# A change to a kernel

A Trainium2 kernel in raw Bass. Each change is traced through the code before it is run; then its result is given, and at the end why.

## The inputs

From the reference program:

~~~python
kernel_name = 'mk_prb_d2_jaxref_r8_f5b2c4'
~~~

The reference program's inputs, by name, type and shape:

~~~text
L0_attn_x: float32 [16, 256, 128]
L0_attn_Wq: float32 [128, 128]
L0_attn_Wk: float32 [128, 128]
L0_attn_Wv: float32 [128, 128]
L0_attn_Wo: float32 [128, 128]
L0_ffn_Wg: float32 [128, 8]
L0_ffn_bg: float32 [8]
L0_ffn_W1: float32 [8, 128, 512]
L0_ffn_b1: float32 [8, 512]
L0_ffn_W2: float32 [8, 512, 128]
L0_ffn_b2: float32 [8, 128]
L1_attn_w_qkv: float32 [128, 384]
L1_attn_w_proj: float32 [128, 128]
L1_attn_b_proj: float32 [128]
L1_ffn_W_r: float32 [128, 128]
L1_ffn_W_k: float32 [128, 128]
L1_ffn_W_v: float32 [128, 128]
L1_ffn_mu_r: float32 [128]
L1_ffn_mu_k: float32 [128]
~~~

## The kernel

This version passes the check below. Parts that the changes do not touch are left out, as marked.

~~~python
import functools
from contextlib import ExitStack
import numpy as np
import concourse.bass as bass
from concourse import mybir
P = 128
D = 128
H, DH = 16, 8
B, T = 16, 256
TOK = B * T
NT = TOK // P
GT = 4
NG = NT // GT
NE, HID, TOPK = 8, 512, 2
NC = HID // P
NS = TOK * TOPK // P + NE - 1
EPS_LN, EPS_DEN, EPS_GATE = 1e-5, 1e-6, 1e-8
BIG = 3.0e38
BIASP, NBIAS = NE * D, NE * D + D
CONSTS = {}
_at = 0
for _name, _n in (("ident", P), ("head_mask", P + H), ("cos", 2 * DH), ("sin", 2 * DH), ("first", NE),
# ... lines 23 to 26 left out
NCONST, NKEPT = _at, CONSTS["ones"][0]
# ... lines 28 to 30 left out
    def put(name, a):
        lo, hi = CONSTS[name]
        c[:, lo:hi] = a
# ... lines 34 to 52 left out
def build(nc, x_in, Wq, Wk, Wv, Wo, Wg, bg, W1, b1, W2, b2, w_qkv, w_proj, b_proj, W_r, W_k, W_v,
          mu_r, mu_k, consts, out):
    f32, f32r, bf16, i32 = mybir.dt.float32, mybir.dt.float32r, mybir.dt.bfloat16, mybir.dt.int32
    ALU, ACT, AX = mybir.AluOpType, mybir.ActivationFunctionType, mybir.AxisListType
    ds = bass.ds
    st = ExitStack()
    def sbuf(name, shape, dt=f32):
        return st.enter_context(nc.sbuf_tensor(name, shape, dt))
    def sem(name):
        return st.enter_context(nc.semaphore(name))
    xn_dram = nc.dram_tensor("xn_rows", (TOK, D), f32, kind="Internal").ap()
    y_dram = nc.dram_tensor("expert_rows", (NS * P, D), f32, kind="Internal").ap()
    cst = sbuf("cst", [P, NKEPT])
    def const(name):
        lo, hi = CONSTS[name]
        return cst[:, lo:hi]
    def passing(name):
        lo, hi = CONSTS[name]
        return cq[:, lo - NKEPT:hi - NKEPT]
    ident = const("ident")
    x_sb = sbuf("x_sb", [P, NT, D])
    NB = 4
    xn = [sbuf(f"xn{p}", [P, GT, D]) for p in range(NB)]
    xT = [sbuf(f"xT{p}", [P, GT, P]) for p in range(2)]
    NQ = 3 * D + NE
    DA = D + H
    NW = 2 * D + DA
# ... lines 80 to 82 left out
    NX = 4
    w1 = [sbuf(f"w1_{n}", [P, HID]) for n in range(NX)]
    b1T = sbuf("b1T", [P, NE * NC])
    w2_sb = sbuf("w2_sb", [P, NE * NC, D])
# ... lines 87 to 96 left out
    bias3 = sbuf("bias3", [P, NBIAS], bf16)
    ones_bf = sbuf("ones_bf", [P, P], bf16)
# ... lines 99 to 131 left out
    slot_exp = sbuf("slot_exp", [1, NS], i32)
    slot_at = sbuf("slot_at", [1, NS], i32)
    slot_tok = sbuf("slot_tok", [P, NS], i32)
    AHEAD = 6
    xg = [sbuf(f"xg{n}", [P, D]) for n in range(NX)]
    ye = [sbuf(f"ye{n}", [P, D]) for n in range(NX)]
    xgT = [sbuf(f"xgT{n}", [P, P]) for n in range(2)]
    hidT = xT
    E9 = DH + 1
    HED = H * E9 * DH
# ... lines 142 to 144 left out
    def kept(r, p):
        return 2 if r else p
# ... lines 147 to 153 left out
    def routing(b, lo, n):
        return b[:, lo * NT * NE:(lo + n) * NT * NE]
# ... lines 156 to 167 left out
    def row(n):
        return r32[:, n, :]
    y_tok, yT0 = sbuf("y_tok", [P, 2 * D])[:, :], sbuf("yT0", [P, 2 * P])[:, :]
    ps_all = st.enter_context(nc.psum_tensor("banks", [P, 8 * 512], f32))
    ps = [ps_all[:, n * 512:(n + 1) * 512] for n in range(8)]
# ... lines 173 to 176 left out
    bias_in, bias_split, bias_rows = sem("bias_in"), sem("bias_split"), sem("bias_rows")
# ... lines 178 to 194 left out
    w2_in = sem("w2_in")
    xgT_ps, xgT_ready, up_ps, gelu_ready = sem("xgT_ps"), sem("xgT_ready"), sem("up_ps"), sem("gelu_ready")
    down_ps, ye_ready = sem("down_ps"), sem("ye_ready")
# ... lines 198 to 205 left out
    ITS = NG // 2
    def from_(g, n):
        return not isinstance(g, int) or g >= n
    def till(g, n):
        return not isinstance(g, int) or g <= n
    def moments(v, layer, g, n):
        for k in range(GT):
            last = nc.vector.bn_stats(stats[n][:, k, :], x_sb[:, ds(g * GT + k, 1), :])
        last.then_inc(ln_stats[layer], 1)
        v.wait_ge(ln_stats[layer], g + 1)
        for k in range(GT):
            last = nc.vector.bn_aggr(mv[n][:, k, :], stats[n][:, k, :])
        last.then_inc(ln_mv[layer], 1)
    def deviation(pool, layer, g, n):
        pool.wait_ge(ln_mv[layer], g + 1)
        nc.gpsimd.tensor_tensor(ve[n][:, :], mv[n][:, :, 1], eps4[:, :], ALU.add).then_inc(ve_ready[layer], 1)
        pool.wait_ge(ve_ready[layer], g + 1)
        nc.gpsimd.tensor_tensor(rstd[n][:, :], ve[n][:, :], mhalf[:, :], ALU.pow).then_inc(rstd_part[layer], 1)
        pool.wait_ge(rstd_part[layer], g + 1)
        nc.gpsimd.tensor_tensor(minus[n][:, :], mv[n][:, :, 0], rstd[n][:, :], ALU.mult).then_inc(shift_part[layer], 1)
        pool.wait_ge(shift_part[layer], g + 1)
        nc.gpsimd.tensor_tensor(shift[n][:, :], zero4[:, :], minus[n][:, :], ALU.subtract).then_inc(rstd_ready[layer], 1)
# ... lines 228 to 241 left out
    def keep_warm(n, bank=2):
        for _ in range(n):
            nc.tensor.matmul(ps[bank], zeros_bf[:, :], zeros_bf[:, :].unsqueeze(1).broadcast_to([P, 4, P]),
                             start=True, stop=True)
    def xT_tensor(pe, g, p):
        pe.wait_ge(xn_ready[0], g + 1)
        if from_(g, 2):
            pe.wait_ge(xT_ready, g - 1)
        for k in range(GT):
            last = nc.tensor.transpose(ps[p][:, k * P:(k + 1) * P], xn[g % NB][:, k, :], ident)
        last.then_inc(xT_ps, 1)
    NV = NQ - 2 * D
    def values1_tensor(pe, g, p):
        pe.wait_ge(xT_ready, g + 1)
        for h in range(2):
            if g:
                pe.wait_ge(v_raw, g * 2 + h - 1)
            for t in range(2):
                last = nc.tensor.matmul(ps[6 + h][:, t * NV:(t + 1) * NV], xT[p][:, 2 * h + t, :], w_in[:, 2 * D:NQ],
                                        start=True, stop=True)
            last.then_inc(v_ps, 1)
    def queries1_tensor(pe, g, h, p):
        if g:
            pe.wait_ge(rope_ready, g * 2 + h - 1)
        for t in range(2):
            last = nc.tensor.matmul(ps[4 + h][:, t * 2 * D:(t + 1) * 2 * D], xT[p][:, 2 * h + t, :], w_in[:, 0:2 * D],
                                    start=True, stop=True)
        last.then_inc(qk_ps, 1)
    def xT_scalar(act, g, p):
        act.wait_ge(xT_ps, g + 1)
        if from_(g, 2):
            act.wait_ge(qk_ps, (g - 1) * 2)
        nc.scalar.copy(xT[p][:, :, :].rearrange("p a b -> p (a b)"), ps[p]).then_inc(xT_ready, 1)
    def values1_scalar(act, g, h):
        act.wait_ge(v_ps, g * 2 + h + 1)
        nc.scalar.copy(qkv3[:, ds(g * GT + 2 * h, 2), 2 * D:NQ],
                       ps[6 + h][:, 0:2 * NV].rearrange("p (t c) -> p t c", t=2)).then_inc(v_raw, 1)
    def by_position(name):
        return const(name).rearrange("p (t d) -> p t d", d=DH).unsqueeze(2).broadcast_to([P, 2, 2 * H, DH])
    def rope_products(v, g, h):
        v.wait_ge(qk_ps, g * 2 + h + 1)
        raw = ps[4 + h].rearrange("p (t h d) -> p t h d", t=2, d=DH)
        for name, a in (("cos", qkv3), ("sin", qk_exp)):
            last = nc.vector.tensor_tensor(a[:, ds(g * GT + 2 * h, 2), 0:2 * D].rearrange("p t (h d) -> p t h d", d=DH),
                                           raw, by_position(name), ALU.mult)
        last.then_inc(rope_ready, 1)
    def split_biases(pool):
        pool.wait_ge(bias_in, 16 * 5)
        nc.gpsimd.tensor_copy(bias_part[:, 0, :], bias_sp[:, :]).then_inc(bias_split, 1)
        pool.wait_ge(bias_split, 1)
        nc.gpsimd.tensor_tensor(bias_rest[:, 0, :], bias_sp[:, :], bias_part[:, 0, :], ALU.subtract).then_inc(bias_split, 1)
        pool.wait_ge(bias_split, 2)
        nc.gpsimd.tensor_copy(bias_part[:, 1, :], bias_rest[:, 0, :]).then_inc(bias_split, 1)
        pool.wait_ge(bias_split, 3)
        nc.gpsimd.tensor_tensor(bias_rest[:, 1, :], bias_rest[:, 0, :], bias_part[:, 1, :], ALU.subtract).then_inc(bias_split, 1)
        pool.wait_ge(bias_split, 4)
        nc.gpsimd.tensor_copy(bias_part[:, 2, :], bias_rest[:, 1, :]).then_inc(bias_split, 1)
    def rope_terms(g, f):
        half = DH // 2
        q = qkv3[:, ds(g * GT, GT), 0:2 * D].rearrange("p t (h d) -> p t h d", d=DH)
        e = qk_exp[:, ds(g * GT, GT), :].rearrange("p t (h d) -> p t h d", d=DH)
        return q[:, :, :, f * half:(f + 1) * half], e[:, :, :, (1 - f) * half:(2 - f) * half]
    def rope_sum(pool, g):
        pool.wait_ge(rope_ready, g * 2 + 2)
        for f in range(2):
            a, b = rope_terms(g, f)
            last = nc.gpsimd.tensor_tensor(a, a, b, ALU.add)
        last.then_inc(rot_ready, 1)
    BY_VECTOR = (NG - 2, NG - 1)
    def rope_sum_vector(v, g, f):
        v.wait_ge(rope_ready, g * 2 + 2)
        a, b = rope_terms(g, f)
        nc.vector.tensor_tensor(a, a, b, ALU.add).then_inc(rot_last, 1)
    def exp_relu(act, g):
        if g in BY_VECTOR:
            act.wait_ge(rot_last, 2 * BY_VECTOR.index(g) + 2)
        else:
            act.wait_ge(rot_ready, g + 1)
        nc.scalar.activation(qk_exp[:, ds(g * GT, GT), :], qkv3[:, ds(g * GT, GT), 0:2 * D], ACT.Exp).then_inc(exp_part, 1)
        if g < NG - 1:
            relu(act, g)
    def relu(act, g):
        act.wait_ge(exp_part, g + 1)
        q = qkv3[:, ds(g * GT, GT), 0:2 * D]
        nc.scalar.activation(q, q, ACT.Relu).then_inc(phi_parts, 1)
    CHUNKS = ((0, NT),)
    NBLOCK = NT + NG
    BLOCKS = NBLOCK * NE
    by_group = ps[3][:, 0:BLOCKS].rearrange("p (g c) -> p g c", g=NG)
    tile_ranks, totals = by_group[:, :, 0:GT * NE], by_group[:, :, GT * NE:]
    def rank_tensor(pe, c):
# ... lines 333 to 335 left out
        if c == 0:
            pe.wait_ge(bias_zero, 1)
            nc.tensor.matmul(o, ones_bf[32:64, :], bias3[32:64, 0:BLOCKS], start=True, stop=False,
                             skip_group_check=True)
        for i in range(lo, hi):
            behind_it = i + i // GT + 1
            nc.tensor.matmul(o[:, behind_it * NE:], ones_bf[:, :],
                             m_bf[:, i, :].unsqueeze(1).broadcast_to([P, NBLOCK - behind_it, NE]),
                             start=False, stop=False, skip_group_check=True)
        nc.tensor.matmul(tile_ranks[:, lo // GT:hi // GT, :], tri_bf[:, :],
                         m_bf[:, lo:hi, :].rearrange("p (g i) e -> p g (i e)", i=GT),
                         start=False, stop=False, skip_group_check=True).then_inc(rank_ps, 1)
    def starts_tensor(pe):
        pe.wait_ge(starts_ready, 1)
        nc.tensor.matmul(ps[3][:, 0:BLOCKS], ones_bf[:, :], starts[:, :].unsqueeze(1).broadcast_to([P, NBLOCK, NE]),
                         start=False, stop=True, skip_group_check=True).then_inc(places_ps, 1)
    def turns_tensor(pe):
        pe.wait_ge(turn_key, 1)
        pe.wait_ge(v_raw, NG * 2)
        nc.tensor.matmul(ps[6][:, 0:NSP], ones_r[:, :].bitcast(f32), by_turn[:, 0, :], start=True, stop=True
                         ).then_inc(turn_keys, 1)
        keep_warm(6)
        pe.wait_ge(turn_ready, 1)
        pe.wait_ge(w_late_ready, 1)
        nc.tensor.matmul(ps[7][:, 0:NSP], row_mat[:, :], turn_hot[:, :], start=True, stop=True).then_inc(slots_ps, 1)
        nc.tensor.matmul(ps[1][0:1, 0:NSP], expert_bf[:, :], turn_hot[:, :], start=True, stop=True).then_inc(exp_ps, 1)
    READY_AT = (20, 25)
    SUMS_AT = tuple(1 + i * 33 // 16 + 2 * sum(i > n for n in READY_AT) for i in range(NT + 2))
    def gather(pool, j):
        n = j % NX
        if j >= NX:
            pool.wait_ge(xgT_ps, j - NX + 1)
        pool.indirect_dma_start(out=xg[n][:, :], out_offset=None, in_=xn_dram,
                                in_offset=bass.IndirectOffsetOnAxis(ap=slot_tok[:, j:j + 1], axis=0)
                                ).then_inc(xg_in[n], 16)
    def slots_till(g):
        return min((g + 1) * GT * TOPK + NE - 1, NS)
    def gather_y(pool, g, n):
        k, i = n // GT, g * GT + n % GT
        if n == 0:
            for m in range(NX):
                pool.wait_ge(ye_out[m], 16 * len(range(m, slots_till(g), NX)))
            pool.wait_ge(phi_ready, 2 * (g + 1))
        pool.indirect_dma_start(out=y_moe[:, i, k, :], out_offset=None, in_=y_dram,
                                in_offset=bass.IndirectOffsetOnAxis(ap=ranki[:, 0, k, i:i + 1], axis=0)
                                ).then_inc(y_in[g], 16)
    Y_SHARED, Y_LAST, Y_BEHIND = 5 * N8, 12, 4
    Y_AT = ([slots_till(0) + 2 + q * 6 // 5 for q in range(Y_SHARED)]
            + [NS - AHEAD + q // 2 for q in range(Y_LAST)])
    def gathers_y(pool, lo, n):
        for q in range(lo, min(lo + n, NG * N8)):
            gather_y(pool, q // N8, q % N8)
    def store(sp, base, s, at):
        j, n = slot(base, s), s % NX
        sp.wait_ge(ye_ready, j + 1)
        sp.dma_start(y_dram.rearrange("(s r) d -> s r d", r=P)[ds(at, 1), :, :].rearrange("a r d -> r (a d)"), ye[n][:, :]
                     ).then_inc(ye_out[n], 16)
    def slot(base, s):
        return base + s
    def load_w1(sp, base, s, e):
        j, n = slot(base, s), s % NX
        if from_(j, NX):
            sp.wait_ge(up_ps, j - NX + 1)
        sp.dma_start(w1[n][:, :], W1[ds(e, 1), :, :].rearrange("a f h -> f (a h)")).then_inc(w1_in[n], 16)
    def xg_transpose(pe, base, s):
        j, n = slot(base, s), s % NX
        pe.wait_ge(xg_in[n], (base // NX + s // NX + 1) * 16)
        if from_(j, 1):
            pe.wait_ge(xgT_ready, j)
        batches = sum(at + 2 < j for at in Y_STEP)
        if batches:
            pe.wait_ge(yT_ready, batches)
        nc.tensor.transpose(ps[6][:, 0:P], xg[n][:, :], ident).then_inc(xgT_ps, 1)
    def up(pe, base, s):
        j, p, n = slot(base, s), s % 2, s % NX
        pe.wait_ge(w1_in[n], (base // NX + s // NX + 1) * 16)
        pe.wait_ge(xgT_ready, j + 1)
        if from_(j, 2):
            pe.wait_ge(gelu_ready, j - 1)
        for c in range(NC):
            last = nc.tensor.matmul(ps[3 + p][:, c * P:(c + 1) * P], w1[n][:, c * P:(c + 1) * P], xgT[p][:, :],
                                    start=True, stop=True)
        last.then_inc(up_ps, 1)
    def down(pe, base, s, e):
        j, p = slot(base, s), s % 2
        pe.wait_ge(gelu_ready, j + 1)
        if from_(j, 1):
            pe.wait_ge(ye_ready, j)
        else:
            pe.wait_ge(w2_in, 16 * NE)
            pe.wait_ge(bias_rows, 16 * 6)
        y = ps[7][:, 0:D]
        nc.tensor.matmul(y, ones_bf[:, :], bias3[:, ds(e * D, D)], start=True, stop=False)
        for c in range(NC):
            last = nc.tensor.matmul(y, hidT[p][:, c, :], w2_sb[:, ds(e * NC + c, 1), :],
                                    start=False, stop=(c == NC - 1))
        last.then_inc(down_ps, 1)
    def xgT_copy(act, base, s):
        j, p = slot(base, s), s % 2
        act.wait_ge(xgT_ps, j + 1)
        if from_(j, 2):
            act.wait_ge(up_ps, j - 1)
        nc.scalar.copy(xgT[p][:, :], ps[6][:, 0:P]).then_inc(xgT_ready, 1)
    def gelu(act, base, s, e):
        j, p = slot(base, s), s % 2
        act.wait_ge(up_ps, j + 1)
        if from_(j, 2):
            act.wait_ge(down_ps, j - 1)
        for c in range(NC):
            last = nc.scalar.activation(hidT[p][:, c, :], ps[3 + p][:, c * P:(c + 1) * P], ACT.Gelu_apprx_tanh,
                                        bias=b1T[:, ds(e * NC + c, 1)])
        last.then_inc(gelu_ready, 1)
    def out_copy(act, base, s):
        j, n = slot(base, s), s % NX
        act.wait_ge(down_ps, j + 1)
        if from_(j, NX):
            act.wait_ge(ye_out[n], (base // NX + s // NX) * 16)
        nc.scalar.copy(ye[n][:, :], ps[7][:, 0:D]).then_inc(ye_ready, 1)
    def some(base, s):
        return not isinstance(base, int) or 0 <= base + s < NS
    def expert_tensor(pe, base, s, expert, between=None, batch=None):
        if base + s == -1:
            up(pe, base, s + 1)
        if some(base, s + 2):
            xg_transpose(pe, base, s + 2)
        if batch is not None:
            attn_transpose(pe, batch)
        if some(base, s + 1) and base + s != -1:
            up(pe, base, s + 1)
        e = expert(base + s) if some(base, s) else None
        if between:
            between()
        if some(base, s):
            down(pe, base, s, e)
    def expert_scalar(act, base, s, expert, between=None, batch=None):
        if batch is not None:
            act.wait_ge(yT_ps, batch + 1)
        if some(base, s + 2):
            xgT_copy(act, base, s + 2)
        if batch is not None:
            attn_yT(act, batch)
        if some(base, s + 1):
            gelu(act, base, s + 1, expert(base + (s + 1)))
        if between:
            between()
        if some(base, s):
            out_copy(act, base, s)
    def phi(v, b, p):
        v.wait_ge(phi_parts, b // 2 + 1)
        nc.vector.scalar_tensor_tensor(out=phib[p][:, :, :], in0=qk_exp[:, ds(b * 2, 2), :], scalar=1.0,
                                       in1=qkv3[:, ds(b * 2, 2), 0:2 * D], op0=ALU.min, op1=ALU.add).then_inc(phi_ready, 1)
    def outer_of(r):
        return outer[r].rearrange("p (h e d) -> p h e d", e=E9, d=DH)
    def attn_keys(act, b, r, p):
        act.wait_ge(phi_ready, b + 1)
        if b >= 1:
            act.wait_ge(high_ready, b * 2 - 1 + r)
            act.wait_ge(low_ready, b * 2 - 1 + r)
        nc.scalar.copy(outer_of(r)[:, :, DH, :], phib[p][:, r, D:2 * D].rearrange("p (h d) -> p h d", d=DH)
                       ).then_inc(den_ready, 1)
    def attn_outer(v, b, r, p):
        k = phib[p][:, r, D:2 * D].rearrange("p (h d) -> p h d", d=DH)
        vv = qkv3[:, ds(b * 2 + r, 1), 2 * D:3 * D].rearrange("p a (e h) -> p h (a e)", h=H)
        if from_(b, 1):
            v.wait_ge(high_ready, b * 2 - 1 + r)
            v.wait_ge(low_ready, b * 2 - 1 + r)
        if r == 0:
            v.wait_ge(phi_ready, b + 1)
        nc.vector.tensor_tensor(outer_of(r)[:, :, 0:DH, :],
                                k.unsqueeze(2).broadcast_to([P, H, DH, DH]),
                                vv.unsqueeze(3).broadcast_to([P, H, DH, DH]), ALU.mult).then_inc(outer_ready, 1)
    def attn_high(act, b, r, p):
        i = b * 2 + r
        act.wait_ge(outer_ready, i + 1)
        act.wait_ge(den_ready, i + 1)
        if from_(b, 2 - r):
            act.wait_ge(cum_ps, b * 2 - (0 if r else 2))
        nc.scalar.copy(high[kept(r, p)], outer[r]).then_inc(high_ready, 1)
    def attn_low(v, b, r, p):
        v.wait_ge(high_ready, b * 2 + r + 1)
        n = kept(r, p)
        nc.vector.tensor_tensor(low[n], outer[r], high[n].bitcast(f32), ALU.subtract).then_inc(low_ready, 1)
    HEADS = ((0, 5), (5, 10), (10, H))
    def attn_cumsum(pe, b, r, p):
# ... lines 520 to 522 left out
        pe.wait_ge(low_ready, i + 1)
        parts = [(tri_r, kept(r, p))] + ([(ones_r, kept(0, p))] if r else [])
        for n, (lo, hi) in enumerate(HEADS):
            cols = slice(lo * E9 * DH, hi * E9 * DH)
            o = ps[n][:, 0:(hi - lo) * E9 * DH]
            for m, (w, at) in enumerate(parts):
                nc.tensor.matmul(o, w[:, :], high[at][:, cols], start=(m == 0), stop=False)
                last = nc.tensor.matmul(o, w[:, :], low[at][:, cols], start=False, stop=(m == len(parts) - 1))
        last.then_inc(cum_ps, 1)
    def attn_apply(v, b, r, p):
        i = b * 2 + r
        v.wait_ge(cum_ps, i + 1)
        if from_(i, 1):
            v.wait_ge(sums_ready, i)
        q = phib[p][:, r, 0:D].rearrange("p (h d) -> p h d", d=DH)
        for n, (lo, hi) in enumerate(HEADS):
            last = nc.vector.tensor_tensor(
                cq4[:, lo:hi, :, :], ps[n][:, 0:(hi - lo) * E9 * DH].rearrange("p (h e d) -> p h e d", e=E9, d=DH),
                q[:, lo:hi, :].unsqueeze(2).broadcast_to([P, hi - lo, E9, DH]), ALU.mult)
        last.then_inc(cq_ready, 1)
    def attn_sums(v, i, r):
        v.wait_ge(cq_ready, i + 1)
        if i >= 2 and r == 0:
            v.wait_ge(y_ready, i // 2)
        nc.vector.tensor_reduce(sums[:, r, :, :], cq4, AX.X, ALU.add).then_inc(sums_ready, 1)
    def attn_reciprocal(v, b):
        v.wait_ge(sums_ready, 2 * b + 2)
        nc.vector.reciprocal(rden, sums[:, :, :, DH]).then_inc(rden_ready, 1)
    def attn_divide(v, b):
        v.wait_ge(rden_ready, b + 1)
        if from_(b, 1):
            v.wait_ge(yT_ps, b)
        nc.vector.scalar_tensor_tensor(out=y_tok.rearrange("p (t h e) -> p t h e", t=2, e=DH),
                                       in0=rden.unsqueeze(3).broadcast_to([P, 2, H, DH]), scalar=1.0 / EPS_DEN,
                                       in1=sums[:, :, :, 0:DH], op0=ALU.min, op1=ALU.mult).then_inc(y_ready, 1)
    Y_COLS = slice(P, 3 * P)
    def attn_transpose(pe, b):
        pe.wait_ge(y_ready, b + 1)
        for t in range(2):
            last = nc.tensor.transpose(ps[6][:, P + t * P:P + (t + 1) * P], y_tok[:, t * P:(t + 1) * P], ident)
        last.then_inc(yT_ps, 1)
    def attn_yT(act, b):
        act.wait_ge(yT_ps, b + 1)
        if from_(b, 1):
            act.wait_ge(o_ps, b)
        nc.scalar.copy(yT0, ps[6][:, Y_COLS]).then_inc(yT_ready, 1)
    def attn_tokens_bank(pe):
        nc.tensor.matmul(ps[5][:, 0:2 * D], zeros_bf[:, :], zeros_bf[:, :].unsqueeze(1).broadcast_to([P, 2, P]),
                         start=True, stop=False, skip_group_check=True).then_inc(tokens_bank, 1)
    def attn_tokens(act, b):
        if b == 0:
            act.wait_ge(tokens_bank, 1)
        else:
            act.wait_ge(x_attn, b)
        nc.scalar.copy(ps[5][:, 0:2 * D].rearrange("p (t c) -> p t c", t=2), x_sb[:, 2 * b:2 * b + 2, :]
                       ).then_inc(tokens_put, 1)
    def attn_project(pe, b):
        pe.wait_ge(tokens_put, b + 1)
        pe.wait_ge(yT_ready, b + 1)
        for t in range(2):
            last = nc.tensor.matmul(ps[5][:, t * D:(t + 1) * D], yT0[:, t * P:(t + 1) * P], wT[:, 0, :],
                                    start=False, stop=True, skip_group_check=True)
        last.then_inc(o_ps, 1)
    def attn_x(act, b):
        act.wait_ge(o_ps, b + 1)
        nc.scalar.copy(x_sb[:, 2 * b:2 * b + 2, :], ps[5][:, 0:2 * D].rearrange("p (t c) -> p t c", t=2)
                       ).then_inc(x_attn, 1)
    Y_STEP = [SUMS_AT[2 * b + 2] + 1 for b in range(B)]
    def steps(eng, expert_step, even, odd, first=None, second=None, third=None, last=None):
        for j in range(-2, SUMS_AT[-1] + 2):
            if first and j == SUMS_AT[0] - 2:
# ... lines 594 to 607 left out
    def view(n):
        at[0] += n
        return qkv[:, at[0] - n:at[0]]
    GP = GT * P
# ... lines 612 to 642 left out
    def x1_of(g):
        return x_sb[:, ds(g * GT, GT), :].rearrange("p a c -> p (a c)")
    def combine(v, g, lo=0, hi=GT):
        def part(n, k):
            i = g * GT + n
            return nc.vector.scalar_tensor_tensor(out=x_sb[:, i, :], in0=y_moe[:, i, k, :], scalar=sel[k][:, i:i + 1],
                                                  in1=x_sb[:, i, :], op0=ALU.mult, op1=ALU.add)
# ... lines 650 to 657 left out
    def x1_moments(v, g):
        v.wait_ge(x1_tile, (g + 1) * GT)
        moments(v, 1, g, g)
    def xT2_transpose(pe, g):
        pe.wait_ge(xn_ready[1], g + 1)
        if from_(g, 1):
            pe.wait_ge(xT2_ready, g)
        else:
            pe.wait_ge(cq_ready, NT)
        if from_(g, 3):
            pe.wait_ge(yT1_ready, g - 2)
        for n in range(GT):
            last = nc.tensor.transpose(ps[1][:, n * P:(n + 1) * P], xn[g % NB][:, n, :], ident)
        last.then_inc(xT2_ps, 1)
    def xT2_of(p):
        return xT2[p].rearrange("p (b t) -> p b t", t=T + 1)
    def xT2_copy(act, g, p):
        act.wait_ge(xT2_ps, g + 1)
        if from_(g, 2):
            act.wait_ge(q_ps, g - 1)
            act.wait_ge(mixed, g - 1)
        nc.scalar.copy(xT2_of(p)[:, :, 1:T + 1], ps[1].rearrange("p (b t) -> p b t", t=T)).then_inc(xT2_ready, 1)
    def mu_scalar(act, g, p):
        act.wait_ge(xT2_ready, g + 1)
        if from_(g, 2):
            act.wait_ge(kf_ps, g - 1)
        for m in range(2):
            last = nc.scalar.activation(mix_t[p][m].rearrange("p (b t) -> p b t", t=T), xT2_of(p)[:, :, 1:T + 1],
                                        ACT.Copy, scale=mu[:, m:m + 1])
        last.then_inc(mu_x, 1)
    def mix(v, g, p):
        v.wait_ge(mu_x, g + 1)
        for m in range(2):
            t = mix_t[p][m].rearrange("p (b t) -> p b t", t=T)
            last = nc.vector.scalar_tensor_tensor(out=t, in0=xT2_of(p)[:, :, 0:T], scalar=one_mu[:, m:m + 1],
                                                  in1=t, op0=ALU.mult, op1=ALU.add)
        last.then_inc(mixed, 1)
    def phi_k_vector(v, g):
        v.wait_ge(kparts, g + 1)
        if from_(g, 1):
            v.wait_ge(KV_ps, g)
        nc.vector.scalar_tensor_tensor(out=phi_k, in0=e_k, scalar=1.0, in1=r_k, op0=ALU.min, op1=ALU.add
                                       ).then_inc(phik_ready, 1)
    def phi_q_vector(v, g):
        v.wait_ge(qparts, g + 1)
        if from_(g, 1):
            v.wait_ge(nd_ps, g)
        nc.vector.scalar_tensor_tensor(out=phi_q, in0=e_q, scalar=1.0, in1=r_q, op0=ALU.min, op1=ALU.add
                                       ).then_inc(phiq_ready, 1)
    def square_keys(v, g):
        v.wait_ge(relu_ready, g + 1)
        if from_(g, 1):
            v.wait_ge(vf_ps, g)
        nc.vector.tensor_tensor(k_act, k_relu, k_relu, ALU.mult).then_inc(kact_ready, 1)
    def mask_KV(v, g):
        v.wait_ge(KV_ps, g + 1)
        if from_(g, 1):
            v.wait_ge(nd_ps, g)
        nc.vector.tensor_tensor(kvm, ps[0].rearrange("p (b c) -> p b c", b=2)[:, :, 0:DA],
                                const("head_mask").unsqueeze(1).broadcast_to([P, 2, DA]), ALU.mult
                                ).then_inc(KV_ready, 1)
    def divide(v, g):
        v.wait_ge(nd_ps, g + 1)
        nc.vector.reciprocal(rcp, nd_bank[:, :, D:DA]).then_inc(rcp_ready, 1)
        v.wait_ge(rcp_ready, g + 1)
        if from_(g, 1):
            v.wait_ge(yT1_ps, g)
        nc.vector.tensor_tensor(y1.rearrange("p (n h d) -> p n h d", h=H, d=DH),
                                nd_bank[:, :, 0:D].rearrange("p n (h d) -> p n h d", d=DH),
                                rcp.unsqueeze(3).broadcast_to([P, GT, H, DH]), ALU.mult).then_inc(y1_ready, 1)
    def ffn(v, g, p):
        v.wait_ge(vf_ps, g + 1)
        v.wait_ge(tanh_ready, g + 1)
        if from_(g, 2):
            v.wait_ge(out_done[p], g // 2 * 16)
        nc.vector.scalar_tensor_tensor(out=res[p], in0=tanh_r, scalar=1.0, in1=ps[5], op0=ALU.add, op1=ALU.mult
                                       ).then_inc(ffn_ready, 1)
    def add_x1(pool, g, p):
        pool.wait_ge(ffn_ready, g + 1)
        nc.gpsimd.tensor_tensor(res[p], res[p], x1_of(g), ALU.add).then_inc(rest_ready, 1)
    def finish(v, g, p):
        v.wait_ge(rest_ready, g + 1)
        v.wait_ge(pr_ps, g + 1)
        nc.vector.tensor_tensor(res[p], ps[4], res[p], ALU.add).then_inc(res_ready, 1)
    def k_scalar(act, g):
        act.wait_ge(kv_ps, g + 1)
        if from_(g, 1):
            act.wait_ge(phik_ready, g)
            act.wait_ge(KV_ps, g)
        nc.scalar.activation(e_k.rearrange("p (n c) -> p n c", c=D), kv_bank[:, :, 0:D], ACT.Exp)
        nc.scalar.activation(r_k.rearrange("p (n c) -> p n c", c=D), kv_bank[:, :, 0:D], ACT.Relu).then_inc(kparts, 1)
        nc.scalar.copy(v_aug[:, :, 0:D], kv_bank[:, :, D:2 * D]).then_inc(v_ready, 1)
    def q_scalar(act, g):
        act.wait_ge(q_ps, g + 1)
        if from_(g, 1):
            act.wait_ge(phiq_ready, g)
        nc.scalar.activation(e_q, ps[7], ACT.Exp)
        nc.scalar.activation(r_q, ps[7], ACT.Relu).then_inc(qparts, 1)
    def yT1_copy(act, g):
        act.wait_ge(yT1_ps, g + 1)
        if from_(g, 1):
            act.wait_ge(pr_ps, g)
        nc.scalar.copy(yT1, ps[1]).then_inc(yT1_ready, 1)
    def keys_scalar(act, g):
        act.wait_ge(kf_ps, g + 1)
        if from_(g, 1):
            act.wait_ge(kact_ready, g)
        nc.scalar.activation(k_relu, ps[5], ACT.Relu).then_inc(relu_ready, 1)
    def gate_scalar(act, g):
        act.wait_ge(r_ps, g + 1)
        if from_(g, 1):
            act.wait_ge(ffn_ready, g)
        nc.scalar.activation(tanh_r, ps[4], ACT.Tanh, scale=0.5).then_inc(tanh_ready, 1)
    def kv_tensor(pe, g, p):
        pe.wait_ge(xT2_ready, g + 1)
        if from_(g, 1):
            pe.wait_ge(v_ready, g)
        else:
            pe.wait_ge(gelu_ready, NS)
            pe.wait_ge(cq_ready, NT)
        for n in range(GT):
            last = nc.tensor.matmul(kv_bank[:, n, :], xT2_of(p)[:, n // 2, 1 + (n % 2) * P:1 + (n % 2) * P + P],
                                    wqkv2[:, D:3 * D], start=True, stop=True)
        last.then_inc(kv_ps, 1)
    def q_tensor(pe, g, p):
        if from_(g, 1):
            pe.wait_ge(y1_ready, g)
        else:
            pe.wait_ge(ye_ready, NS)
            pe.wait_ge(xgT_ready, NS)
        nc.tensor.matmul(ps[7], wqkv2[:, 0:D], xT2_of(p)[:, :, 1:T + 1], start=True, stop=True).then_inc(q_ps, 1)
    def y1_transpose(pe, g):
        pe.wait_ge(y1_ready, g + 1)
        pe.wait_ge(xT2_ready, min(g + 3, NG) if isinstance(g, int) else g + 3)
        for n in range(GT):
            last = nc.tensor.transpose(ps[1][:, n * P:(n + 1) * P], y1[:, n * P:(n + 1) * P], ident)
        last.then_inc(yT1_ps, 1)
    def gates_tensor(pe, g, p):
        pe.wait_ge(mixed, g + 1)
        if from_(g, 1):
            pe.wait_ge(tanh_ready, g)
        if from_(g, 2):
            pe.wait_ge(res_ready, g - 1)
        for n in range(GT):
            last = nc.tensor.matmul(ps[4][:, n * P:(n + 1) * P], mix_t[p][0][:, n * P:(n + 1) * P], wT[:, 1, :],
                                    start=True, stop=True)
        last.then_inc(r_ps, 1)
    def keys_tensor(pe, g, p):
        if from_(g, 1):
            pe.wait_ge(ffn_ready, g)
        else:
            pe.wait_ge(x_attn, B)
        nc.tensor.matmul(ps[5], wT[:, 2, :], mix_t[p][1], start=True, stop=True).then_inc(kf_ps, 1)
    def project2_tensor(pe, g):
        pe.wait_ge(yT1_ready, g + 1)
        pe.wait_ge(tanh_ready, min(g + 2, NG) if isinstance(g, int) else g + 2)
        nc.tensor.matmul(ps[4], ones_bf[:, :], bias3[:, BIASP:BIASP + D].unsqueeze(1).broadcast_to([P, GT, D]),
                         start=True, stop=False, skip_group_check=True)
        for n in range(GT):
            last = nc.tensor.matmul(ps[4][:, n * P:(n + 1) * P], yT1[:, n * P:(n + 1) * P], wproj[:, :],
                                    start=False, stop=(n == GT - 1), skip_group_check=True)
        last.then_inc(pr_ps, 1)
    def KV_tensor(pe, g):
        pe.wait_ge(phik_ready, g + 1)
        pe.wait_ge(v_ready, g + 1)
        if from_(g, 1):
            pe.wait_ge(KV_ready, g)
        for b in range(2):
            for r in range(2):
                n = 2 * b + r
                last = nc.tensor.matmul(ps[0][:, b * 256:b * 256 + DA], phi_k[:, n * D:(n + 1) * D],
                                        v_aug[:, n, :], start=(r == 0), stop=(r == 1))
        last.then_inc(KV_ps, 1)
    def values_tensor(pe, g):
        pe.wait_ge(kact_ready, g + 1)
        for n in range(GT):
            last = nc.tensor.matmul(ps[5][:, n * P:(n + 1) * P], k_act[:, n * P:(n + 1) * P], wT[:, 3, :],
                                    start=True, stop=True)
        last.then_inc(vf_ps, 1)
    def nd_tensor(pe, g):
        pe.wait_ge(KV_ready, g + 1)
        pe.wait_ge(phiq_ready, g + 1)
        if from_(g, 1):
            pe.wait_ge(y1_ready, g)
        for n in range(GT):
            last = nc.tensor.matmul(nd_bank[:, n, 0:DA], phi_q[:, n * P:(n + 1) * P], kvm[:, n // 2, :],
                                    start=True, stop=True)
        last.then_inc(nd_ps, 1)
    AHEAD2 = 3
    def group_tensor(pe, g, p):
# ... lines 848 to 850 left out
        keys_tensor(pe, g, p)
        if g and till(g, NG - 2):
            xT2_transpose(pe, g + 1)
        q_tensor(pe, g, p)
# ... lines 855 to 861 left out
    LAST, LASTP, HALF = NG - 1, (NG - 1) % 2, GT // 2
    def out_half(h):
        return ps[2 * h][:, 0:HALF * P]
# ... lines 865 to 890 left out
    def last_scalar(act):
        g = LAST
        k_scalar(act, g)
        q_scalar(act, g)
        gate_scalar(act, g)
        yT1_copy(act, g - 1)
        keys_scalar(act, g)
        act.wait_ge(pr_ps, g)
        for h in range(2):
            act.wait_ge(yT1_half_ps, h + 1)
            nc.scalar.copy(yT1[:, h * HALF * P:(h + 1) * HALF * P], ps[2 * h + 1][:, h * HALF * P:(h + 1) * HALF * P]
                           ).then_inc(yT1_half, 1)
# ... lines 903 to 955 left out
            mu_scalar(act, g + 1, 1 - p)
        if till(g, NG - 3):
            normalise(act, 1, g + 2)
    def group_pool(pool, g, p):
        if till(g, NG - 2):
            add_x1(pool, g, p)
        if g + AHEAD2 < NG:
            deviation(pool, 1, g + AHEAD2, g + AHEAD2)
        gathers_y(pool, len(Y_AT) + g * Y_BEHIND, Y_BEHIND)
    def groups(eng, group):
        for g in range(NG - 1):
            group(eng, g, g % 2)
    def place_of(eng):
        reg = eng.alloc_register("place")
        def place(j):
            eng.reg_load(reg, slot_at[0:1, ds(j, 1)])
            return eng.snap(reg, min_val=0, max_val=NS - 1)
        return place
    def expert_of(eng):
        reg = eng.alloc_register("expert")
        def expert(j):
            eng.reg_load(reg, slot_exp[0:1, ds(j, 1)])
            return eng.snap(reg, min_val=0, max_val=NE - 1)
        return expert
    with nc.Block() as block:
        @block.sync
        def _(sp):
            def load_x(g):
                tiles = slice(g * GT, (g + 1) * GT)
                sp.dma_start(x_sb[:, tiles, :],
                             x_in.rearrange("b t d -> (b t) d").rearrange("(n p) d -> p n d", p=P)[:, tiles, :]
                             ).then_inc(x_loaded[g], 16)
            load_x(0)
            load_x(1)
            sp.wait_ge(wts_in, 16 * 4)
            for g in range(2, NG):
                load_x(g)
            for n, w in enumerate((Wo, W_r, W_k, W_v)):
                sp.dma_start(w_raw[:, 3 + n, :], w).then_inc(w_late_in, 16)
            sp.dma_start(w_raw[0:NE * NC, 7, :], b1.rearrange("e (c p) -> (e c) p", p=P)).then_inc(w_late_in, 16)
            sp.dma_start(bg_sb[:, :], bg.rearrange("(a e) -> a e", a=1).broadcast_to([P, NE])).then_inc(bias_in, 16)
            sp.dma_start(bias_sp[:, 0:BIASP // P], b2.rearrange("e h -> (e h)").rearrange("(p c) -> p c", p=P)).then_inc(bias_in, 16)
            sp.dma_start(bias_sp[:, BIASP // P:NBIAS // P], b_proj.rearrange("(p c) -> p c", p=P)).then_inc(bias_in, 16)
            sp.dma_start(mu[:, 0:1], mu_r.rearrange("(p c) -> p c", p=P)).then_inc(bias_in, 16)
            sp.dma_start(mu[:, 1:2], mu_k.rearrange("(p c) -> p c", p=P)).then_inc(bias_in, 16)
            def save(g):
                n = g % NB
                sp.wait_ge(xn_ready[0], g + 1)
                sp.dma_start(xn_dram.rearrange("(n p) d -> p n d", p=P)[:, g * GT:(g + 1) * GT, :], xn[n][:, :, :]
                             ).then_inc(xn_saved[n], 16)
# ... lines 1006 to 1015 left out
            for n in range(3):
                for lo, hi in ((0, BIASP), (BIASP, NBIAS)):
                    sp.dma_start(bias3[n:n + 1, lo:hi].rearrange("a (p c) -> a p c", p=P),
                                 bias_part[:, n, lo // P:hi // P]).then_inc(bias_rows, 16)
            rows = y_dram.rearrange("(p r) d -> p (r d)", p=P)
            for lo in range(0, NS * D, NT * D):
                n = min(NT * D, NS * D - lo)
                sp.dma_start(rows[:, lo:lo + n], x_sb[:, :, :].rearrange("p n d -> p (n d)")[:, 0:n]).then_inc(y_filled, 16)
            def load_w2(e):
                sp.wait_ge(tab_ps, e + 1)
                sp.dma_start(w2_sb[:, e * NC:(e + 1) * NC, :], W2[e, :, :].rearrange("(c p) f -> p c f", p=P)
                             ).then_inc(w2_in, 16)
            sp.wait_ge(exp_ready, 1)
            expert, place = expert_of(sp), place_of(sp)
            for s in range(NX):
                load_w1(sp, 0, s, expert(s))
                load_w2(2 * s)
                load_w2(2 * s + 1)
            sp.wait_ge(idx_ready, 2)
            sp.wait_ge(y_filled, 16 * 3)
            for j in range(NX, NS + NX + 1):
                if j < NS:
                    load_w1(sp, j - j % NX, j % NX, expert(j))
                if j > NX:
                    m = j - NX - 1
                    store(sp, m - m % NX, m % NX, place(m))
            def save_out(g, p):
                sp.wait_ge(res_ready, g + 1)
                sp.dma_start(out.rearrange("b t d -> (b t) d").rearrange("(n p) d -> p n d", p=P)[:, ds(g * GT, GT), :],
                             res[p].rearrange("p (n d) -> p n d", n=GT)).then_inc(out_done[p], 16)
            for g in range(NG - 1):
# ... lines 1047 to 1056 left out
        def _(act):
# ... lines 1058 to 1090 left out
            nc.scalar.activation(wT[:, 3, :], ps[0][:, 3 * P:4 * P], ACT.Copy, scale=0.5)
            nc.scalar.copy(b1T[:, :], ps[1][:, 0:NE * NC]).then_inc(w_late_ready, 1)
            for g in range(1, NG - 1):
                exp_relu(act, g)
# ... lines 1095 to 1106 left out
            def even(i):
                if i >= 3 and i % 2:
                    attn_x(act, i // 2 - 1)
                    if i < NT:
                        attn_tokens(act, i // 2)
                if i == NT:
                    mu_scalar(act, 0, 0)
            def last():
                act.wait_ge(pads, 3)
                xT2_copy(act, 0, 0)
            def odd(i):
                if i + 2 < NT:
                    attn_keys(act, i // 2 + 1, i % 2, 1 - i // 2 % 2)
                    attn_high(act, i // 2 + 1, i % 2, 1 - i // 2 % 2)
                if NT - 6 <= i < NT - 2:
                    lo = i % 2 * 2
                    normalise(act, 1, (i - (NT - 6)) // 2, lo, lo + 2)
                if i == 3:
                    relu(act, NG - 1)
                if i == NT:
                    act.wait_ge(warmed, 1)
                    nc.scalar.activation(scrap["scalar"], scrap["zero"], ACT.Exp)
            def first():
                act.wait_ge(pool_const, 4)
                nc.scalar.activation(scrap["scalar"], scrap["zero"], ACT.Gelu_apprx_tanh).then_inc(warmed, 1)
                attn_tokens(act, 0)
                attn_keys(act, 0, 0, 0)
                attn_keys(act, 0, 1, 0)
            def second():
                attn_high(act, 0, 0, 0)
            def third():
                attn_high(act, 0, 1, 0)
# ... lines 1139 to 1144 left out
        def _(pool):
# ... lines 1146 to 1150 left out
            for g in range(NG):
                if g not in BY_VECTOR:
                    rope_sum(pool, g)
                if g + 5 < NG:
# ... lines 1155 to 1161 left out
            for j in range(AHEAD):
                gather(pool, j)
            for j in range(NS):
                if j + AHEAD < NS:
                    gather(pool, j + AHEAD)
                for q, at in enumerate(Y_AT):
# ... lines 1168 to 1175 left out
        def _(pe):
# ... lines 1177 to 1195 left out
            for n in range(4):
                nc.tensor.transpose(ps[0][:, n * P:(n + 1) * P], w_raw[:, 3 + n, :], ident)
            nc.tensor.transpose(ps[1][:, 0:NE * NC], w_raw[0:NE * NC, 7, :], ident[0:NE * NC, 0:NE * NC]
                                ).then_inc(w_late_ps, 1)
            keep_warm(13)
            for c in range(len(CHUNKS)):
                rank_tensor(pe, c)
            keep_warm(5)
            starts_tensor(pe)
            keep_warm(8)
            turns_tensor(pe)
            keep_warm(10, 0)
            for g in range(NG):
                pe.wait_ge(hot_by_tile, g + 1)
                pe.wait_ge(hot_by_row, g + 1)
                for n in range(N8):
                    last = nc.tensor.matmul(ps[2][:, 0:2 * NSP], hot_lo[g][:, n // 2, :, n % 2],
                                            hot_val[g % 2][:, :, n // 2, :, n % 2],
                                            start=(g == 0 and n == 0), stop=False, skip_group_check=True)
                last.then_inc(tab_ps, 1)
                keep_warm(2 if g + 1 < NG else 20, 0)
            pe.wait_ge(rope_ready, NG * 2)
            attn_tokens_bank(pe)
            pe.wait_ge(exp_ready, 1)
            pe.wait_ge(late_in, 16 * 2)
            pe.wait_ge(idx_ready, 2)
            expert = expert_of(pe)
            def even(i):
                if i >= 3 and i % 2:
                    attn_project(pe, i // 2 - 1)
                if i == NT:
                    kv_tensor(pe, 0, 0)
                if i < NT:
                    attn_cumsum(pe, i // 2, i % 2, i // 2 % 2)
            def odd(i):
                if i == NT:
                    xT2_transpose(pe, 1)
            def last():
                xT2_transpose(pe, 0)
            steps(pe, lambda pe, base, s, between=None, batch=None: expert_tensor(pe, base, s, expert, between, batch),
                  even, odd, last=last)
            groups(pe, group_tensor)
            last_tensor(pe)
        @block.vector
        def _(v):
            TT, TS, RED = nc.vector.tensor_tensor, nc.vector.tensor_scalar, nc.vector.tensor_reduce
            nc.vector.memset(zeros_bf[:, :], 0.0).then_inc(zeros_ready, 1)
            nc.vector.memset(bias3[:, :], 0.0).then_inc(bias_zero, 1)
            v.wait_ge(consts_in, 16)
            def loaded_moments(g):
                v.wait_ge(x_loaded[g], 16)
                moments(v, 0, g, g)
            n_route = [0]
            def done(ins):
                n_route[0] += 1
                ins.then_inc(route, 1)
                v.wait_ge(route, n_route[0])
# ... lines 1253 to 1255 left out
                def per_tile(a):
                    return a.unsqueeze(2).broadcast_to([P, n, NE])
                def per_expert(a):
                    return a.unsqueeze(1).broadcast_to([P, n, NE])
# ... lines 1260 to 1290 left out
            v.wait_ge(rank_ps, len(CHUNKS))
            done(TS(e8i[:, 0, :], totals[:, NG - 1, :], float(P - 1), None, ALU.add))
            done(TS(e8i[:, 1, :], e8i[:, 0, :], 7, None, ALU.logical_shift_right))
            done(nc.vector.tensor_copy(e8[:, 0, :], e8i[:, 1, :]))
            done(TT(upto8[:, :, :], const("upto").rearrange("p (a e) -> p a e", e=NE),
# ... lines 1296 to 1309 left out
            done(nc.vector.scalar_tensor_tensor(out=turn[:, 3:4], in0=turn[:, 1:2], scalar=float(P), in1=turn[:, 2:3],
                                                op0=ALU.mult, op1=ALU.add))
            TS(by_turn[:, 0, :], ident[:, 0:NSP], turn[:, 3:4], None, ALU.mult).then_inc(turn_key, 1)
            flat = "p k (g i) e -> p k g (i e)"
            done(TT(prod.rearrange(flat, i=GT), tile_ranks.unsqueeze(1).broadcast_to([P, TOPK, NG, GT * NE]),
# ... lines 1315 to 1318 left out
            done(RED(turn[:, 4:5], by_turn[:, 1, :], AX.X, ALU.add))
            TS(turn_hot[:, :], row_no2[:, 0:NSP, 0], turn[:, 4:5], None, ALU.is_equal).then_inc(turn_ready, 1)
            done(nc.vector.tensor_copy(ranki[:, 0, :, :], rank[:, :, :]))
            TS(ranki[:, 1, :, :], ranki[:, 0, :, :], 7, None, ALU.logical_shift_right)
# ... lines 1323 to 1329 left out
            v.wait_ge(exp_ps, 1)
            nc.vector.tensor_copy(slot_exp[:, :], ps[1][0:1, 0:NS]).then_inc(exp_ready, 1)
            v.wait_ge(xT_ready, NG)
            v.wait_ge(qk_ps, NG * 2)
            v.wait_ge(w_late_ps, 1)
            def hot(o, numbers, n, at):
                return TT(o, numbers[:, 0:n, :].unsqueeze(1).broadcast_to([P, N8 // 2, n, 2]), pairs(at, n), ALU.is_equal)
            def pairs(a, n):
                return a.rearrange("p (j t) -> p j t", t=2).unsqueeze(2).broadcast_to([P, N8 // 2, n, 2])
            def slots_hot(g):
                if g >= 2:
                    v.wait_ge(hot_by_tile, g - 1)
                    v.wait_ge(hot_by_row, g - 1)
                hot(hot_hi[g % 2], slot_no2, NSP, pos_hi[:, g, :]).then_inc(hot_ready, 1)
# ... lines 1344 to 1357 left out
            done(nc.vector.tensor_copy(tab[:, :], ps[2][:, NSP:NSP + NS]))
            TT(slot_tok[:, :], ps[2][:, 0:NS], tab[:, :], ALU.add).then_inc(idx_ready, 1)
            v.wait_ge(slots_ps, 1)
            nc.vector.tensor_copy(slot_at[:, :], ps[7][0:1, 0:NS]).then_inc(idx_ready, 1)
            rope_products(v, NG - 1, 1)
            for f in range(2):
# ... lines 1364 to 1366 left out
            def gates():
                done(nc.vector.reciprocal(row(8), row(5)))
                done(TT(row(7), row(6), row(8), ALU.mult))
                done(nc.vector.scalar_tensor_tensor(out=row(9), in0=row(8), scalar=EPS_GATE, in1=row(7), op0=ALU.add, op1=ALU.add))
                done(nc.vector.reciprocal(row(3), row(9)))
                TT(sel[0][:, :], row(8), row(3), ALU.mult)
                done(TT(sel[1][:, :], row(7), row(3), ALU.mult))
# ... lines 1374 to 1411 left out
_INS = ['L0_attn_x', 'L0_attn_Wq', 'L0_attn_Wk', 'L0_attn_Wv', 'L0_attn_Wo', 'L0_ffn_Wg', 'L0_ffn_bg', 'L0_ffn_W1',
        'L0_ffn_b1', 'L0_ffn_W2', 'L0_ffn_b2', 'L1_attn_w_qkv', 'L1_attn_w_proj', 'L1_attn_b_proj', 'L1_ffn_W_r',
        'L1_ffn_W_k', 'L1_ffn_W_v', 'L1_ffn_mu_r', 'L1_ffn_mu_k']
def kernel(**inputs):
# ... lines 1416 to 1419 left out
    for name in _INS:
        a = np.ascontiguousarray(inputs[name])
        arrays[f"in_{name}"] = a
        args.append(nc.dram_tensor(f"in_{name}", a.shape, mybir.dt.from_np(a.dtype), kind="ExternalInput").ap())
    arrays["in_consts"] = constant_table()
    args.append(nc.dram_tensor("in_consts", (P, NCONST), mybir.dt.float32, kind="ExternalInput").ap())
    out = nc.dram_tensor("out_0", (B, T, D), mybir.dt.float32, kind="ExternalOutput").ap()
# ... lines 1427 to 1430 left out
~~~

## The check

Each version is built for the chip and then run in the instruction-level simulator with its race detector on. The run must end, and the outputs must be finite and agree with the reference within bounds. A version can fail by a data race, a semaphore race, a deadlock, NaN or inf, wrong values, a read of memory that it has not written, or a refusal by the build. The simulator fills memory that was never written with NaN and refuses most reads of bytes that still belong to an earlier tile.

## Change 1, to the kernel above

~~~diff
--- before.py
+++ after.py
@@ -416,19 +416,28 @@
             last = nc.tensor.matmul(ps[3 + p][:, c * P:(c + 1) * P], w1[n][:, c * P:(c + 1) * P], xgT[p][:, :],
                                     start=True, stop=True)
         last.then_inc(up_ps, 1)
+    NY, NBIASES = 6, 3
+    def result(j):
+        n = j % NY
+        return ps[7][:, n * D:(n + 1) * D] if n < 4 else ps[5][:, (n - 2) * D:(n - 1) * D]
+    def down_biases(pe, j, expert):
+        if j == 0:
+            pe.wait_ge(w2_in, 16 * NE)
+            pe.wait_ge(bias_rows, 16 * 6)
+        slots = range(j, min(j + NBIASES, NS))
+        if slots[-1] >= NY:
+            pe.wait_ge(ye_ready, slots[-1] - NY + 1)
+        experts = [expert(i) for i in slots]
+        for i, e in zip(slots, experts):
+            nc.tensor.matmul(result(i), ones_bf[:, :], bias3[:, ds(e * D, D)], start=True, stop=False,
+                             skip_group_check=True)
+        return experts
     def down(pe, base, s, e):
         j, p = slot(base, s), s % 2
         pe.wait_ge(gelu_ready, j + 1)
-        if from_(j, 1):
-            pe.wait_ge(ye_ready, j)
-        else:
-            pe.wait_ge(w2_in, 16 * NE)
-            pe.wait_ge(bias_rows, 16 * 6)
-        y = ps[7][:, 0:D]
-        nc.tensor.matmul(y, ones_bf[:, :], bias3[:, ds(e * D, D)], start=True, stop=False)
         for c in range(NC):
-            last = nc.tensor.matmul(y, hidT[p][:, c, :], w2_sb[:, ds(e * NC + c, 1), :],
-                                    start=False, stop=(c == NC - 1))
+            last = nc.tensor.matmul(result(j), hidT[p][:, c, :], w2_sb[:, ds(e * NC + c, 1), :],
+                                    start=False, stop=(c == NC - 1), skip_group_check=True)
         last.then_inc(down_ps, 1)
     def xgT_copy(act, base, s):
         j, p = slot(base, s), s % 2
@@ -450,9 +459,10 @@
         act.wait_ge(down_ps, j + 1)
         if from_(j, NX):
             act.wait_ge(ye_out[n], (base // NX + s // NX) * 16)
-        nc.scalar.copy(ye[n][:, :], ps[7][:, 0:D]).then_inc(ye_ready, 1)
+        nc.scalar.copy(ye[n][:, :], result(j)).then_inc(ye_ready, 1)
     def some(base, s):
         return not isinstance(base, int) or 0 <= base + s < NS
+    slot_experts = []
     def expert_tensor(pe, base, s, expert, between=None, batch=None):
         if base + s == -1:
             up(pe, base, s + 1)
@@ -462,11 +472,13 @@
             attn_transpose(pe, batch)
         if some(base, s + 1) and base + s != -1:
             up(pe, base, s + 1)
-        e = expert(base + s) if some(base, s) else None
+        j = base + s
+        if some(base, s) and j % NBIASES == 0:
+            slot_experts[:] = down_biases(pe, j, expert)
         if between:
             between()
         if some(base, s):
-            down(pe, base, s, e)
+            down(pe, base, s, slot_experts[j % NBIASES])
     def expert_scalar(act, base, s, expert, between=None, batch=None):
         if batch is not None:
             act.wait_ge(yT_ps, batch + 1)
@@ -976,6 +988,12 @@
         def expert(j):
             eng.reg_load(reg, slot_exp[0:1, ds(j, 1)])
             return eng.snap(reg, min_val=0, max_val=NE - 1)
+        return expert
+    def experts_of(eng, n):
+        regs = [eng.alloc_register(f"expert{i}") for i in range(n)]
+        def expert(j):
+            eng.reg_load(regs[j % n], slot_exp[0:1, ds(j, 1)])
+            return eng.snap(regs[j % n], min_val=0, max_val=NE - 1)
         return expert
     with nc.Block() as block:
         @block.sync
@@ -1219,7 +1237,7 @@
             pe.wait_ge(exp_ready, 1)
             pe.wait_ge(late_in, 16 * 2)
             pe.wait_ge(idx_ready, 2)
-            expert = expert_of(pe)
+            expert = experts_of(pe, NBIASES)
             def even(i):
                 if i >= 3 and i % 2:
                     attn_project(pe, i // 2 - 1)
~~~

### Trace

1. The hunks, in order.
   - `result(j)`: six output places, four in `ps[7]` (0:512) and two in `ps[5]` (256:384, 384:512).
   - `down_biases`: bias matmuls for three slots at once, each `start=True`, with a `ye_ready` wait per batch from j = 6 on.
   - `down`: loses its `ye_ready >= j` wait and its own bias matmul; the `w2_in` and `bias_rows` waits move to `down_biases`.
   - `out_copy`: reads `result(j)`.
   - `expert_tensor`: calls `down_biases` when j % 3 == 0 and keeps the values in `slot_experts`.
   - `experts_of`: three registers on the tensor engine instead of one.

2. Slot counts. NS = 4096*2/128 + 8 - 1 = 71.
   - Batches start at j = 0, 3, 6, ..., 69. j=0 covers 0..2, j=3 covers 3..5, j=69 covers 69 and 70.
   - `slot_experts[j % NBIASES]` gives index 0 for 69 and 1 for 70, inside a list of two.
   - Places: j=0..3 lie in bank 7 at 0, 128, 256, 384; j=4 is `ps[5][:, 256:384]`; j=5 is `ps[5][:, 384:512]`. No index leaves a bank.

3. Are the registers still valid when `down` uses them? j=0 loads registers 0, 1, 2, and register 0 is loaded next at j=3, after `down(2)` in the program. Each value is snapped after its load. `pe.wait_ge(exp_ready, 1)` precedes the first load, so `slot_exp` has been written. This closes.

4. Is a place overwritten before it is copied out? At j=6 the batch is 6, 7, 8, which reuse places 0, 1, 2. The wait is `ye_ready >= 8 - 6 + 1 = 3`, so copies 0..2 are finished. At j=69 it is 70 - 5 = 65, which covers copy 64, the last user of place 4. Same-byte reuse within the loop is closed by `pe.wait_ge(ye_ready, slots[-1] - NY + 1)`. Can the larger wait deadlock? At PE step 6 it needs three copies, all of slots whose `down` was issued before. It does not.

5. Moved waits: at j=0 `w2_in >= 128` and `bias_rows >= 96` stand before the first bias matmul, and every later `down` follows on the same queue. Initial reuse of bank 7 was formerly guarded by `pe.wait_ge(idx_ready, 2)`, whose second increment is the vector read of `ps[7]`. That line remains.

6. Bank-level ordering on bank 7. The Trainium skill's PSUM page says two engines must not touch one bank and quadrant together, even at disjoint columns. Formerly `down(j)` waited for `ye_ready >= j`, so copy j-1 was done before bank 7 was written again. Now `down(1)` waits only for `gelu_ready >= 2`.
   - ScalarE at step 0 issues `xgT_copy(2)`, `gelu(1)`, then `out_copy(0)`. Semaphore value 2 is therefore reached before `out_copy(0)` starts.
   - `out_copy(0)` waits for `down_ps >= 1` and reads `ps[7][:, 0:128]`.
   - The tensor engine at step 1 issues `xg_transpose(3)`, which waits for `xgT_ready >= 3`, also given before `out_copy(0)`. Then comes `up(2)`, waiting for `xgT_ready >= 3` and `gelu_ready >= 1`. Then comes `down(1)`, writing `ps[7][:, 128:256]` on all 128 partitions.
   - None of these waits covers `ye_ready >= 1`. Copy 0 and `down(1)` have no order.

7. Could another wait order the pair through `between` work? The `steps` body is left out, so the exact interleaving is partly hidden. The pattern repeats at j=2, 3, 7, 8, 9 and on to the end. The printed PE hooks (`attn_project`, `attn_cumsum`) run for only some steps: SUMS_AT has 34 entries over about 73 steps. Steps without a hook have only the waits of step 6. The bias batch is no better: at j=6 it writes bank 7 after `ye_ready >= 3`, while `out_copy(3)` from bank 7 may still be pending.

8. Does the passing code treat the bank as the unit? `xg_transpose` waits for `yT_ready` although it writes `ps[6][:, 0:P]` and `attn_yT` reads columns P:3P. `expert_scalar` waits for `yT_ps` before `xgT_copy`. Those waits concern disjoint columns of one bank, so the removed `ye_ready` wait was also bank protection.

9. Bank 5 now has a second use. `attn_tokens` writes and `attn_x` reads columns 0:256 on ScalarE, while the tensor engine writes 256:512 in `down_biases` and `down` for j % 6 in {4, 5}. `down_biases(3)` has no semaphore wait at all (5 >= 6 is false) and writes bank 5 for slots 4 and 5. Nothing in it mentions `x_attn` or `tokens_put`, a second possible conflict.

10. Written bits. `attn_tokens_bank` sets the bits of `ps[5][:, 0:256]` once; `attn_project` relies on them with `start=False` to add onto the tokens. The skill states that a starting matmul clears the whole 2 KiB bank's bits in the quadrants written. The bias matmul for slot 4 or 5 is `start=True` in bank 5, so the next `attn_project` overwrites and loses the residual. Likewise, at j=0 the starts for slots 1 and 2 clear slot 0's bits. `down(0)` with c=0 then overwrites slot 0's bias, and c=1..3 add. This is finite but wrong. `skip_group_check=True` silences only the group check.

11. The end of bank 5. Slot 70 is place 4, and `keys_tensor(0)` writes all of `ps[5]` after only `x_attn >= B` by its own printed wait. `ye_ready >= NS` stands later, in `q_tensor`. The lines before `keys_tensor` in `group_tensor` are left out, so this stays undecided.

12. Weighing. Two faults stand: the unordered ScalarE read against the tensor write in bank 7 from slot 1 on, and the cleared bits, which would spoil values at the final comparison. The race is met first, early in the expert loop, with the detector on. The forecast is a PSUM bank conflict; wrong values would be the result should the detector compare only overlapping bytes.

Verdict before the run: it fails with a data race (chance of passing: 4 in 100).

### Result

The version failed with a data race.

~~~text
PsumBankConflict: PSUM bank conflict (core 0): PE WRITE(banks) and the earlier Activation READ(banks) both use PSUM bank 7, partitions 0-31, and nothing orders them: the earlier instruction is Activation instruction #117 and engine PE is only synchronized with Activation instructions through #115.
Prior Instruction I-1687 : ACT TensorCopy wait:S[down_ps]>=1 out=[dt.float32@ye0_set:[[128, 128], [1, 128]]] in=[dt.float32@banks_set+3584:[[4096, 128], [1, 128]]]  update:S[ye_ready]++1
Current Instruction I-6199 :  PE Matmult out=[dt.float32@banks_set+3712:[[4096, 128], [1, 128]]] in=[dt.float32@w2_sb_set:R[PE_tmp_6197][[4096, 128], [1, 128]], dt.float32@xT1_set:[[512, 128], [1, 128]]] start_tensor_calc=False stop_tensor_calc=False tile_size=(128, 128) tile_position=(0, 0) 
~~~

## Trying a fix

Step 6: I-6199 is `down(1)` writing at +3712 and I-1687 `out_copy(0)` reading at +3584; PE is synchronized through Activation #115, not #117. Restored `ye_ready` waits order bank 7. Steps 9 and 10: results leave `ps[5]`, and only a batch's first bias matmul starts.

~~~diff
--- before.py
+++ after.py
@@ -417,8 +417,8 @@
                                     start=True, stop=True)
         last.then_inc(up_ps, 1)
-    NY, NBIASES = 6, 3
+    NBIASES = 3
     def result(j):
-        n = j % NY
-        return ps[7][:, n * D:(n + 1) * D] if n < 4 else ps[5][:, (n - 2) * D:(n - 1) * D]
+        n = j % NBIASES
+        return ps[7][:, n * D:(n + 1) * D]
     def down_biases(pe, j, expert):
         if j == 0:
@@ -426,9 +426,9 @@
             pe.wait_ge(bias_rows, 16 * 6)
         slots = range(j, min(j + NBIASES, NS))
-        if slots[-1] >= NY:
-            pe.wait_ge(ye_ready, slots[-1] - NY + 1)
+        if from_(j, 1):
+            pe.wait_ge(ye_ready, j)
         experts = [expert(i) for i in slots]
         for i, e in zip(slots, experts):
-            nc.tensor.matmul(result(i), ones_bf[:, :], bias3[:, ds(e * D, D)], start=True, stop=False,
+            nc.tensor.matmul(result(i), ones_bf[:, :], bias3[:, ds(e * D, D)], start=(i == j), stop=False,
                              skip_group_check=True)
         return experts
@@ -436,4 +436,6 @@
         j, p = slot(base, s), s % 2
         pe.wait_ge(gelu_ready, j + 1)
+        if from_(j, 1):
+            pe.wait_ge(ye_ready, j)
         for c in range(NC):
             last = nc.tensor.matmul(result(j), hidT[p][:, c, :], w2_sb[:, ds(e * NC + c, 1), :],
~~~

Every bank 7 write now follows copy j-1, and copy j follows `down_ps`. Three places fill 384 of 512 columns; one start clears the bank, so the other two biases overwrite and each `down` adds. Bank 5 keeps its tokens. The batch's wait stands before `between`, whose scheduling in `steps` is left out, so a deadlock is the main risk; the printed hooks show no such cycle. Chance of passing: 87 in 100.

The patched version passed the check.

The run confirms that the kernel passes with bank 7 ordered and bank 5 left alone; it was not run on a chip. The patch cures the fault and keeps the batched biases and registers. It gives up the six places and any overlap of `down(j)` with `out_copy(j-1)`, and every third slot's hook now also follows that copy. The `start=(i == j)` hunk was not tested alone.

## Why change 1 failed

The message's rule is one bank, the same partitions and nothing ordering the two. It agrees with the Trainium skill's PSUM page, where a TensorE write against a ScalarE read was measured as a collision even at disjoint columns. Before the change, `pe.wait_ge(ye_ready, j)` in `down` protected the bank. A chip would be harmed when the accesses overlap; not run.

The trace in hindsight. Step 6 decided it, with the exact pair.

Step 7 is false in "`out_copy(3)` from bank 7 may still be pending". Before the j = 6 batch, `xg_transpose(8)` waits `xgT_ready >= 8`, given by `xgT_copy(7)`, which ScalarE issues after `out_copy(4)`; copy 3 is done. The batch at j = 3 does bear out that the bias batch is no better: its slot 3 lies in bank 7, and `xg_transpose(5)` waits only for `xgT_copy(4)`, which ScalarE issues before `out_copy(2)`. Its "Steps without a hook have only the waits of step 6" is too broad: from j = 9 on `xg_transpose` also waits for `yT_ready`. The pair at slot 1 is not touched by that.

Step 7 worked around the left-out `steps` body, and the message settles that nothing there orders the pair. No run reported the bank 5 sharing (steps 9, 11) or the cleared bits (step 10), since the failing run ended at the race. The patched version has neither: results stay out of bank 5, and in each batch only the first bias matmul starts, so the batch's open groups keep their bits.

To carry over. When a change packs several slots' outputs into one PSUM bank and drops a wait on the copy-out, check for each matmul that every read or write by another engine in the same bank and quadrant, not just in its own columns, is ordered before or after it. Check too that no `start=True` falls in a bank and quadrant where a later `start=False` matmul must still add to what is already there.
